# Fast attention path: value matmuls, head transposes and output-projection transposes split into halves and spread over more loop steps

A Trainium2 kernel in raw Bass, reviewed for correctness before it was run.

## The reference

~~~python
import numpy as np
import jax
import jax.numpy as jnp
def _softmax(x, axis=-1):
    return jax.nn.softmax(x, axis=axis)
def _gelu(x):
    return jax.nn.gelu(x, approximate=True)
def _silu(x):
    return jax.nn.silu(x)
def _sigmoid(x):
    return jax.nn.sigmoid(x)
def _layernorm(x, axis=-1, eps=1e-05):
    m = jnp.mean(x, axis=axis, keepdims=True)
    v = jnp.var(x, axis=axis, keepdims=True)
    return (x - m) / jnp.sqrt(v + eps)
def _scatter_add(tgt, idx, src, axis=0):
    return tgt.at[idx].add(src)
def _segment_sum(src, seg, n):
    return jax.ops.segment_sum(src, seg, n)
kernel_name = 'mk_prb_d1_jaxref_r8_c1e1c4'
def setup_inputs(seed: int=0):
    np.random.seed(seed)
    _w = jnp.asarray
    def _L0_attn_setup():
        import jax, jax.numpy as jnp
        import numpy as np
        D_MODEL = 128
        N_HEADS = 16
        HEAD_DIM = D_MODEL // N_HEADS
        D_LATENT = 32
        LAMBDA_DECAY = 0.01
        TIME_STEP = 0.01
        CLAMP = 10000.0
        def _reference_tuple_inner(x, Wq, Wk, Wv, Wo, W_down_kv, W_up_k, W_up_v):
            B, S, _ = x.shape
            q = x @ Wq
            k = x @ Wk
            v = x @ Wv
            latent_kv = (k + v) @ W_down_kv
            k_rec = latent_kv @ W_up_k
            v_rec = latent_kv @ W_up_v
            def heads(t):
                return t.reshape(B, S, N_HEADS, HEAD_DIM).transpose(0, 2, 1, 3)
            qh, kh, vh = (heads(q), heads(k_rec), heads(v_rec))
            scale = 1.0 / (jnp.sqrt(jnp.float32(D_MODEL)) + 1e-08)
            scores = jnp.einsum('bhqd,bhkd->bhqk', qh, kh) * scale
            scores = jnp.clip(jnp.nan_to_num(scores, nan=-1000000000.0), -CLAMP, CLAMP)
            idx = jnp.arange(S, dtype=jnp.float32)
            decay = jnp.exp(-LAMBDA_DECAY * TIME_STEP * jnp.abs(idx[:, None] - idx[None, :]))
            scores = scores * decay[None, None, :, :]
            scores = jnp.clip(jnp.nan_to_num(scores, nan=-1000000000.0), -CLAMP, CLAMP)
            attn = jax.nn.softmax(scores, axis=-1)
            out = jnp.einsum('bhqk,bhkd->bhqd', attn, vh)
            out = out.transpose(0, 2, 1, 3).reshape(B, S, D_MODEL)
            return (out @ Wo, latent_kv)
        key = jax.random.key(seed)
        ks = jax.random.split(key, 8)
        B, S = (2, 256)
        def w(k, i, o):
            return jax.random.normal(k, (i, o), dtype=jnp.float32) * 0.02
        return {'x': jax.random.normal(ks[0], (B, S, D_MODEL), dtype=jnp.float32), 'Wq': w(ks[1], D_MODEL, D_MODEL), 'Wk': w(ks[2], D_MODEL, D_MODEL), 'Wv': w(ks[3], D_MODEL, D_MODEL), 'Wo': w(ks[4], D_MODEL, D_MODEL), 'W_down_kv': w(ks[5], D_MODEL, D_LATENT), 'W_up_k': w(ks[6], D_LATENT, D_MODEL), 'W_up_v': w(ks[7], D_LATENT, D_MODEL)}
    _L0_attn_in = _L0_attn_setup()
    def _L0_ffn_setup():
        import jax, jax.numpy as jnp
        import numpy as np
        E = 8
        TOP_K = 2
        H = 128
        F = 512
        LN_EPS = 1e-12
        key = jax.random.key(seed)
        ks = jax.random.split(key, 9)
        s = lambda k, shape, scale: jax.random.normal(k, shape, dtype=jnp.float32) * scale
        return {'hidden_states': s(ks[0], (4, 256, H), 1.0), 'Wr': s(ks[1], (E, H), 0.02), 'br': jnp.zeros((E,), jnp.float32), 'W1': s(ks[2], (E, F, H), 0.02), 'b1': jnp.zeros((E, F), jnp.float32), 'W2': s(ks[3], (E, H, F), 0.02), 'b2': jnp.zeros((E, H), jnp.float32), 'ln_w': jnp.ones((H,), jnp.float32), 'ln_b': jnp.zeros((H,), jnp.float32)}
    _L0_ffn_in = _L0_ffn_setup()
    _d = {'L0_attn_x': _L0_attn_in['x'], 'L0_attn_Wq': _L0_attn_in['Wq'], 'L0_attn_Wk': _L0_attn_in['Wk'], 'L0_attn_Wv': _L0_attn_in['Wv'], 'L0_attn_Wo': _L0_attn_in['Wo'], 'L0_attn_W_down_kv': _L0_attn_in['W_down_kv'], 'L0_attn_W_up_k': _L0_attn_in['W_up_k'], 'L0_attn_W_up_v': _L0_attn_in['W_up_v'], 'L0_ffn_Wr': _L0_ffn_in['Wr'], 'L0_ffn_br': _L0_ffn_in['br'], 'L0_ffn_W1': _L0_ffn_in['W1'], 'L0_ffn_b1': _L0_ffn_in['b1'], 'L0_ffn_W2': _L0_ffn_in['W2'], 'L0_ffn_b2': _L0_ffn_in['b2'], 'L0_ffn_ln_w': _L0_ffn_in['ln_w'], 'L0_ffn_ln_b': _L0_ffn_in['ln_b']}
    _x0 = _d['L0_attn_x']
    _d['L0_attn_x'] = jax.random.normal(jax.random.fold_in(jax.random.key(seed), 1), (4, 512, 128), dtype=_x0.dtype)
    del _x0
    return _d
def reference(L0_attn_x, L0_attn_Wq, L0_attn_Wk, L0_attn_Wv, L0_attn_Wo, L0_attn_W_down_kv, L0_attn_W_up_k, L0_attn_W_up_v, L0_ffn_Wr, L0_ffn_br, L0_ffn_W1, L0_ffn_b1, L0_ffn_W2, L0_ffn_b2, L0_ffn_ln_w, L0_ffn_ln_b):
    def _L0_attn_ref(x, Wq, Wk, Wv, Wo, W_down_kv, W_up_k, W_up_v):
        import jax, jax.numpy as jnp
        import numpy as np
        D_MODEL = 128
        N_HEADS = 16
        HEAD_DIM = D_MODEL // N_HEADS
        D_LATENT = 32
        LAMBDA_DECAY = 0.01
        TIME_STEP = 0.01
        CLAMP = 10000.0
        def _reference_tuple_inner(x, Wq, Wk, Wv, Wo, W_down_kv, W_up_k, W_up_v):
            B, S, _ = x.shape
            q = x @ Wq
            k = x @ Wk
            v = x @ Wv
            latent_kv = (k + v) @ W_down_kv
            k_rec = latent_kv @ W_up_k
            v_rec = latent_kv @ W_up_v
            def heads(t):
                return t.reshape(B, S, N_HEADS, HEAD_DIM).transpose(0, 2, 1, 3)
            qh, kh, vh = (heads(q), heads(k_rec), heads(v_rec))
            scale = 1.0 / (jnp.sqrt(jnp.float32(D_MODEL)) + 1e-08)
            scores = jnp.einsum('bhqd,bhkd->bhqk', qh, kh) * scale
            scores = jnp.clip(jnp.nan_to_num(scores, nan=-1000000000.0), -CLAMP, CLAMP)
            idx = jnp.arange(S, dtype=jnp.float32)
            decay = jnp.exp(-LAMBDA_DECAY * TIME_STEP * jnp.abs(idx[:, None] - idx[None, :]))
            scores = scores * decay[None, None, :, :]
            scores = jnp.clip(jnp.nan_to_num(scores, nan=-1000000000.0), -CLAMP, CLAMP)
            attn = jax.nn.softmax(scores, axis=-1)
            out = jnp.einsum('bhqk,bhkd->bhqd', attn, vh)
            out = out.transpose(0, 2, 1, 3).reshape(B, S, D_MODEL)
            return (out @ Wo, latent_kv)
        return _reference_tuple_inner(x, Wq, Wk, Wv, Wo, W_down_kv, W_up_k, W_up_v)[0]
    def _L0_ffn_ref(hidden_states, Wr, br, W1, b1, W2, b2, ln_w, ln_b):
        import jax, jax.numpy as jnp
        import numpy as np
        E = 8
        TOP_K = 2
        H = 128
        F = 512
        LN_EPS = 1e-12
        bsz, seqlen, h = hidden_states.shape
        x = hidden_states.reshape(-1, h)
        logits = x @ Wr.T + br
        topk_vals, topk_idx = jax.lax.top_k(logits, TOP_K)
        topk_w = jax.nn.softmax(topk_vals, axis=-1)
        out = jnp.zeros_like(x)
        for e in range(E):
            cw = jnp.sum(topk_w * (topk_idx == e), axis=-1)
            y = jax.nn.gelu(x @ W1[e].T + b1[e], approximate=False) @ W2[e].T + b2[e]
            out = out + cw[:, None] * y
        z = out + x
        mu = jnp.mean(z, axis=-1, keepdims=True)
        var = jnp.mean(jnp.square(z - mu), axis=-1, keepdims=True)
        z = (z - mu) * jax.lax.rsqrt(var + LN_EPS) * ln_w + ln_b
        return z.reshape(bsz, seqlen, h)
    x = L0_attn_x
    xn = _layernorm(x, axis=-1)
    x = x + _L0_attn_ref(xn, L0_attn_Wq, L0_attn_Wk, L0_attn_Wv, L0_attn_Wo, L0_attn_W_down_kv, L0_attn_W_up_k, L0_attn_W_up_v) + _L0_ffn_ref(xn, L0_ffn_Wr, L0_ffn_br, L0_ffn_W1, L0_ffn_b1, L0_ffn_W2, L0_ffn_b2, L0_ffn_ln_w, L0_ffn_ln_b)
    return x
_drawn_inputs = setup_inputs
def setup_inputs(seed=0):
    import zlib
    import numpy as np
    out = dict(_drawn_inputs(seed))
    spreads = {'L0_ffn_br': (0.0, 0.1),
     'L0_ffn_b1': (0.0, 0.8),
     'L0_ffn_b2': (0.0, 0.511),
     'L0_ffn_ln_w': (1.0, 0.2),
     'L0_ffn_ln_b': (0.0, 0.323)}
    factors = {'L0_attn_Wq': 8.0,
     'L0_attn_Wk': 8.0,
     'L0_attn_Wv': 8.0,
     'L0_attn_Wo': 8.0,
     'L0_attn_W_down_kv': 8.0,
     'L0_attn_W_up_k': 8.0,
     'L0_attn_W_up_v': 8.0,
     'L0_ffn_W1': 2.927,
     'L0_ffn_W2': 2.674}
    for name, (base, spread) in spreads.items():
        noise = np.random.default_rng([zlib.crc32(name.encode()), seed]).standard_normal(out[name].shape)
        drawn = base * np.exp(spread * noise) if base else spread * noise
        out[name] = jnp.asarray(drawn.astype(out[name].dtype))
    for name, factor in factors.items():
        out[name] = (out[name] * factor).astype(out[name].dtype)
    return out
~~~

## The kernel before

This version passed the check below.

Parts that the change does not touch are left out, as marked.

~~~python
import concourse.bass as bass
from concourse import mybir
from contextlib import ExitStack
fp32 = mybir.dt.float32
bf16 = mybir.dt.bfloat16
i32 = mybir.dt.int32
ALU = mybir.AluOpType
ACT = mybir.ActivationFunctionType
AX = mybir.AxisListType
P = 128
B, S, D = 4, 512, 128
HEADS, HD = 16, 8
LATENT = 32
EXPERTS, F = 8, 512
QT = S // P
TILES = B * QT
PAIRS = B * HEADS
FC = F // P
CLAMP = 10000.0
SCALE = 1.0 / (float(D) ** 0.5 + 1e-8)
SLOTS = 2
SAFE = 64.0
GROUP = 4
GROUPS = PAIRS // GROUP
UNITS = 2 * PAIRS
DUOS = UNITS // 2
DUO_SLOTS = 4
SCORE_SLOTS = 3
OUT_BANK, TURN_BANK = 6, 7
OUTPUTS_AFTER, HEADS_AFTER, TURN_AFTER, NORMAL_AFTER = 4, 11, 13, 15
PARTS = 3
PRODUCTS = [(0, 0), (0, 1), (1, 0), (0, 2), (2, 0), (1, 1)]
ROW_STEP = 8
HEAD_ROWS = HD * ROW_STEP
COUPLES = HEADS // 2
RIGHT, LEFT, KEYS = 0, 1, 2
STACKED = len(PRODUCTS) * 16
SPLIT_STEPS = 10
TOP = 2
WORK = (TOP * TILES * P + EXPERTS * (P - 1)) // P
Y_PAIRS = (WORK + 1) // 2
PANEL = 2 * F + D + FC
VW = HD + 1
VL = D + EXPERTS
VL_TILES = 3
VL_BANKS = -(-TILES // VL_TILES)
ROUTED = (2 * VL_TILES, TILES)
X_SLOTS = 4
ROUNDER = 1.5 * 2.0 ** 30
HALF_TILE = (P - 1) / 2
HOT = 8
HOT_WIDE = P * HOT + WORK * TOP * TILES
UNIT = 2 * S
NORM_ROWS = 32
CHAIN = dict(identity=(0, D), wk=(D, 2 * D), wv=(2 * D, 3 * D), w_down=(3 * D, 3 * D + LATENT))
CHAIN_WIDE = 3 * D + LATENT
REST = {}
REST_WIDE = 0
# ... lines 59 to 63 left out
def build(nc, x_tiles, chain, w_up, w_router, rest, hot, weights, decay, fold, mend, out):
    with ExitStack() as ctx:
        def sb(name, shape, dt=fp32):
            return ctx.enter_context(nc.sbuf_tensor(name, shape, dt))
        def sem(name):
            return ctx.enter_context(nc.semaphore(name))
# ... lines 70 to 82 left out
        shared = sb("shared", [P, 8192])
        probs_fast = shared[:].rearrange("p (q c h n) -> p q c h n", q=DUO_SLOTS, c=2, h=2)
        x_rows = shared[:, 0:X_SLOTS * D].rearrange("p (a d) -> p a d", d=D)
        norm_test = shared[:, UNIT:UNIT + S]
# ... lines 87 to 124 left out
        kT_sb = sb("kT_sb", [D, TILES * P])
        v_sb = sb("v_sb", [P, TILES, HEADS, VW])
        attn = qT_sb[:].rearrange("p (t h d) -> p t h d", t=TILES, h=HEADS)
        fold_sb = sb("fold_sb", [P, 3, S])
# ... lines 129 to 143 left out
        starts_b = hot_b[:, P * HOT:HOT_WIDE].rearrange("p (j n) -> p j n", n=TOP * TILES)
        inv_fast = sb("inv_fast", [P, QT, GROUP, 1])
        stacked = sb("stacked", [P, 2, 3, COUPLES, S], bf16)
        stacked_words = stacked[:].rearrange("p b a j s -> p b (a j s)").bitcast(fp32)
# ... lines 148 to 166 left out
        ps = ctx.enter_context(nc.psum_tensor("ps", [P, 8, 512], fp32))
        q_scr = nc.dram_tensor("q_scr", (PAIRS, HD, S), fp32, kind="Internal").ap()
        k_scr = nc.dram_tensor("k_scr", (PAIRS, HD, S), fp32, kind="Internal").ap()
        xn_scr = nc.dram_tensor("xn_scr", (P * TILES, D), fp32, kind="Internal").ap()
        y_scr = nc.dram_tensor("y_scr", (P * WORK, D), fp32, kind="Internal").ap()
# ... lines 172 to 189 left out
        sel_ready, prefix_psum, rows_ready, tiles_hot, lanes_hot, source_psum, source_ready = (
            sem(n) for n in ("sel_ready", "prefix_psum", "rows_ready", "tiles_hot", "lanes_hot", "source_psum", "source_ready"))
        scores_ready, scores_read, max_ready, probs_ready = (
            sem(n) for n in ("scores_ready", "scores_read", "max_ready", "probs_ready"))
        probsT_psum, probsT_ready, attn_psum, attn_read = (
            sem(n) for n in ("probsT_psum", "probsT_ready", "attn_psum", "attn_read"))
        x_tile_in = [sem(f"x_tile_in{u}") for u in range(X_SLOTS)]
        y_out = [sem(f"y_out{u}") for u in range(2)]
        y_back = [sem(f"y_back{b}") for b in range(B)]
        xT_psum, xT_read, panel_ready, hT_psum, hidden_ready, y_psum, y_read = (
            sem(n) for n in ("xT_psum", "xT_read", "panel_ready", "hT_psum", "hidden_ready", "y_psum", "y_read"))
        combine_step, acc_ready = sem("combine_step"), sem("acc_ready")
        squares_ready, norms_psum, norms_read, checks_ready, checks_psum, flag_ready = (
            sem(n) for n in ("squares_ready", "norms_psum", "norms_read", "checks_ready", "checks_psum", "flag_ready"))
        parts_ready = [sem(f"{name}_parts_ready") for name in ("right", "left", "keys")]
        left_step = sem("left_step")
        rows_in = [[sem(f"{name}_rows_in{u}") for u in range(2)] for name in ("right", "left", "keys")]
        pool_step = sem("pool_step")
        fast_scores, fast_fixed, fast_probs, fast_used, fast_heads, fast_outT, fast_done, fast_step, out_clear = (
            sem(n) for n in ("fast_scores", "fast_fixed", "fast_probs", "fast_used", "fast_heads",
                             "fast_outT", "fast_done", "fast_step", "out_clear"))
        attnT_psum, attnT_ready, wo_psum, z_var, z_root, z_scaled, xb_step, rest_step, rest_ready, out_ready = (
            sem(n) for n in ("attnT_psum", "attnT_ready", "wo_psum", "z_var", "z_root", "z_scaled",
                             "xb_step", "rest_step", "rest_ready", "out_ready"))
        root_step = sem("root_step")
        STATS_AT = (62, 72, 86, 102)
        PROJECT_GROUPS = (9, 11, 13)
        PROJECT_AT = [TURN_AFTER + 2 * GROUP * group + 4 for group in PROJECT_GROUPS]
        LAST_TURN, LAST_ATTENTION, LAST_PROJECTION = (TURN_BANK, 0), (1, 2), (3, 4)
        HALF = S // 2
        MULTIPLY_AT = [n + 2 for n in PROJECT_AT]
        def score_bank(n):
            return 2 * ((n + 1) % SCORE_SLOTS)
        def batch_at(n, units, step=0):
            return units.index(n - step) if n - step in units else None
        def head_rows(ap, b):
            return ap[:, b * S:(b + 1) * S]
        def half_tiles(half):
            return slice(half * TILES // 2, (half + 1) * TILES // 2)
        def unit(n):
            duo, couple = divmod(n, 2)
            return duo // QT, duo % QT, couple
        def folding(tile):
            return RIGHT if tile < QT // 2 else LEFT
        def vl_place(t):
            return t // VL_TILES, t % VL_TILES * VL
        NORMS_AT, VERDICT_AT, CHECK_AT, FLAG_AT = 3, 6, 8, 10
        LEFT_AT = (10, 17, 24, 31)
        LEFT_STEPS = (0, 1, 3, 4, 6)
        FIRST_SPLIT_AT = 4
        Y_BANKS = (6, 7)
        block = ctx.enter_context(nc.Block())
        @block.gpsimd
        def _(pool):
            nc.gpsimd.memset(shift[0:1, 0:1], 1.0).then_inc(root_arg, 1)
            nc.gpsimd.memset(stacked_words[:, 0, :], 0.0).then_inc(rows_clear, 1)
            nc.gpsimd.memset(all_ones[:], 1.0).then_inc(ones_set, 1)
            nc.gpsimd.memset(v_sb[:, :, :, HD:VW], 1.0).then_inc(v_ones, 1)
            nc.gpsimd.memset(minus_half, -0.5).then_inc(xb_step, 1)
            pool.wait_ge(rest_in, 16)
# ... lines 250 to 254 left out
            def split_step(b, step):
                side, at = divmod(step, 5)
                kind, rows = ((RIGHT, qT_sb), (KEYS, kT_sb))[side]
                into, ready = parts[:, b % 2, kind], parts_ready[kind]
# ... lines 259 to 281 left out
            def split(b):
                for step in range(SPLIT_STEPS):
                    split_step(b, step)
            batch_tiles = lambda b: slice(b * QT, (b + 1) * QT)
            wide = lambda row: row.unsqueeze(1).to_broadcast([P, QT, D])
            def shift_again(b):
# ... lines 288 to 291 left out
            for i in range(WORK):
                if i >= X_SLOTS:
                    pool.wait_ge(xT_psum, i - X_SLOTS + 1)
                nc.gpsimd.indirect_dma_start(x_rows[:, i % X_SLOTS, :], None, xn_scr,
                                             bass.IndirectOffsetOnAxis(ap=source_i[:, i:i + 1], axis=0)).then_inc(x_tile_in[i % X_SLOTS], 16)
                step, odd = divmod(i - FIRST_SPLIT_AT, 2)
                if 0 <= step < SPLIT_STEPS and not odd:
                    split_step(0, step)
            def gather(b, n):
                t, c = b * QT + n // TOP, n % TOP
                at = c * TILES + t
                nc.gpsimd.indirect_dma_start(gathered[:, c, t, :], None, y_scr,
                                             bass.IndirectOffsetOnAxis(ap=y_row[:, at:at + 1], axis=0)).then_inc(y_back[b], 16)
            def combine_step_of(b, at):
# ... lines 306 to 392 left out
        def _(sp):
# ... lines 394 to 431 left out
            def store(tiles, count):
                sp.wait_ge(out_ready, count)
                sp.dma_start(out[:, tiles, :], z[:, tiles, :]).then_inc(stored, 16)
            with sp.If(fast == 1):
# ... lines 436 to 470 left out
        def _(pe):
            pe.wait_ge(chain_in, 3 * 16)
            nc.tensor.matmul(ps[0:LATENT, 0, 0:D], wdown, wkT, start=True, stop=False)
            nc.tensor.matmul(ps[0:LATENT, 0, 0:D], wdown, wvT, start=False, stop=True).then_inc(prep_psum, 1)
            pe.wait_ge(prep_copied, 1)
            nc.tensor.matmul(ps[:, 1, 0:2 * D], wlatT_sb[:], wup_sb[:], start=True, stop=True).then_inc(prep_psum, 1)
            def turn_tokens(b):
                pe.wait_ge(xn_ready, (b + 1) * QT // 2)
# ... lines 479 to 500 left out
            def project(b):
                tok = slice(b * S, (b + 1) * S)
                if b:
                    pe.wait_ge(qk_ready, 2 * b)
                nc.tensor.matmul(ps[:, 6, :], wq_cols, xnT[:, tok], start=True, stop=True)
                nc.tensor.matmul(ps[:, 7, :], wk_rec[:], xnT[:, tok], start=True, stop=True).then_inc(qk_psum, 1)
            def norms(round):
                pe.wait_ge(casts_ready, 1)
                pe.wait_ge(squares_ready, 4 * (round + 1))
                pe.wait_ge(v_ready, 3 + round)
                for n in range(4):
                    last = nc.tensor.matmul(ps[NORM_ROWS * n:NORM_ROWS * (n + 1), 2 + round, :], ones_b[:], squares[:, 4 * round + n, :],
                                            start=True, stop=True)
                last.then_inc(norms_psum, 1)
# ... lines 515 to 520 left out
            tiles = ps[:, 0, 0:(TILES + 1) * EXPERTS].rearrange("p (t e) -> p t e", e=EXPERTS)
            nc.tensor.matmul(tiles[:, 0, :], below_b[:], sel[:, 0, :], start=True, stop=True, skip_group_check=True)
            for t in range(TILES):
                last = nc.tensor.matmul(tiles[:, t + 1:, :], all_ones[:], sel[:, t:t + 1, :].to_broadcast([P, TILES - t, EXPERTS]),
                                        start=(t == 0), stop=(t == TILES - 1), skip_group_check=True)
                if t == 0:
                    nc.tensor.matmul(tiles[:, 1:TILES, :], below_b[:], sel[:, 1:, :], start=False, stop=False, skip_group_check=True)
            last.then_inc(prefix_psum, 1)
            project(1)
# ... lines 530 to 533 left out
            for n in range(TOP * TILES):
                if n % HOT == 0:
                    pe.wait_ge(lanes_hot, n // HOT + 1)
                last = nc.tensor.matmul(ps[:, 1, 0:2 * WORK], lane_hot[:, n // HOT, :, n % HOT],
                                        tile_hot[:, 1:3, :, n].rearrange("p a j -> p (a j)"),
                                        start=(n == 0), stop=(n == TOP * TILES - 1))
# ... lines 540 to 542 left out
            def turn_places(i):
# ... lines 544 to 546 left out
                else:
                    pe.wait_ge(xT_read, i - 1)
                nc.tensor.transpose(ps[:, 4 + i % 2, 0:P], x_rows[:, i % X_SLOTS, :], ident).then_inc(xT_psum, 1)
            def widen(i):
                s = i % 2
# ... lines 552 to 557 left out
                for c in range(FC):
                    last = nc.tensor.matmul(ps[:, s, c * P:(c + 1) * P], panel[:, i % 4, c * P:(c + 1) * P], x_cols[:, s, :],
                                            start=True, stop=True)
                last.then_inc(hT_psum, 1)
            def narrow(i):
                pe.wait_ge(hidden_ready, i + 1)
                if i < 2:
                    pe.wait_ge(qk_ready, 2 * B)
                else:
                    pe.wait_ge(y_read, i - 1)
                for c in range(FC):
                    last = nc.tensor.matmul(ps[:, Y_BANKS[i % 2], 0:D], hidden[:, i % 2, c, :], panel[:, i % 4, F + c * D:F + (c + 1) * D],
                                            start=(c == 0), stop=(c == FC - 1))
                last.then_inc(y_psum, 1)
            for n in range(WORK + 1):
                if n == 1:
                    widen(0)
                if n < WORK:
                    turn_places(n)
                if n >= 2:
                    widen(n - 1)
                if 2 <= n < WORK:
                    narrow(n - 2)
                if n == NORMS_AT:
                    norms(1)
                if n == CHECK_AT:
                    pe.wait_ge(checks_ready, 1)
                    nc.tensor.transpose(ps[0:1, 2, 0:P], verdict[:, 0:1], ident)
                    nc.tensor.transpose(ps[0:1, 2, P:P + NORM_ROWS], verdict[0:NORM_ROWS, 1:2], ident[0:NORM_ROWS, 0:NORM_ROWS]).then_inc(checks_psum, 1)
            def turn_attention(b):
                for t in range(QT):
                    last = nc.tensor.transpose(ps[:, TURN_BANK, t * P:(t + 1) * P],
                                               attn[:, b * QT + t, :, :].rearrange("p h d -> p (h d)"), ident)
                last.then_inc(attnT_psum, 1)
            def project_attention(b):
                pe.wait_ge(attnT_ready, b + 1)
                for t in range(QT):
                    last = nc.tensor.matmul(ps[:, TURN_BANK, t * D:(t + 1) * D], attnT[:, b * QT + t, :], wo_sb,
                                            start=True, stop=True)
                last.then_inc(wo_psum, 1)
            pe.wait_ge(flag_ready, 1)
            fast = pe.value_load(flag[0:1, 0:1], min_val=0, max_val=1)
            with pe.If(fast == 1):
                def scores(n):
                    group, tile, couple = unit(n)
                    b, pair = divmod(2 * group + couple, COUPLES)
                    fold = folding(tile)
                    if n % (UNITS // B) == 0:
                        for kind in (RIGHT, KEYS):
                            pe.wait_ge(rows_in[kind][b % 2], (b // 2 + 1) * STACKED)
                    elif n % (UNITS // B) == QT:
                        pe.wait_ge(rows_in[LEFT][b % 2], (b // 2 + 1) * STACKED)
                    if n >= SCORE_SLOTS:
                        pe.wait_ge(fast_probs, n - SCORE_SLOTS + 1)
                    elif n == 1:
                        pe.wait_ge(xT_read, WORK)
                    for head in range(2):
                        rows = slice(head * HEAD_ROWS, (head + 1) * HEAD_ROWS)
                        last = nc.tensor.matmul(ps[:, score_bank(n) + head, :], stacked[rows, b % 2, KEYS, pair, tile * P:(tile + 1) * P],
                                                stacked[rows, b % 2, fold, pair, :], start=True, stop=True)
                    last.then_inc(fast_scores, 1)
                def outputs(duo):
                    group, tile, _ = unit(2 * duo)
                    pe.wait_ge(fast_probs, 2 * (duo + 1))
                    if tile == 0:
                        if group:
                            pe.wait_ge(fast_heads, group)
                        else:
                            pe.wait_ge(v_ones, 1)
                            pe.wait_ge(out_clear, 1)
                    for g in range(GROUP):
                        b, h = divmod(group * GROUP + g, HEADS)
                        last = nc.tensor.matmul(ps[32 * g:32 * g + VW, OUT_BANK, :], v_sb[:, b * QT + tile, h, :],
                                                probs_fast[:, duo % DUO_SLOTS, g // 2, g % 2, :],
                                                start=tile == 0, stop=tile == QT - 1, skip_group_check=True)
                    last.then_inc(fast_used, 1)
                def turn(group):
                    pe.wait_ge(fast_heads, group + 1)
                    if group:
                        pe.wait_ge(fast_done, group)
                    if group - 1 in PROJECT_GROUPS:
                        pe.wait_ge(out_ready, PROJECT_GROUPS.index(group - 1) + 1)
                    for t in range(QT):
                        last = nc.tensor.transpose(ps[:, TURN_BANK, t * P:(t + 1) * P], out_heads[:, t * P:(t + 1) * P], ident)
                    last.then_inc(fast_outT, 1)
                scores(0)
                narrow(WORK - 2)
                scores(1)
                narrow(WORK - 1)
                for n in range(UNITS + 4 * GROUP):
                    if 2 <= n < UNITS:
                        scores(n)
                    duo, odd = divmod(n - OUTPUTS_AFTER, 2)
                    if 0 <= duo < DUOS and not odd:
                        outputs(duo)
                    group, at = divmod(n - TURN_AFTER, 2 * GROUP)
                    if 0 <= group < GROUPS - 1 and at == 0:
                        turn(group)
                    if (b := batch_at(n, PROJECT_AT)) is not None:
                        pe.wait_ge(fast_done, PROJECT_GROUPS[b] + 1)
                        turn_attention(b)
                    if (b := batch_at(n, MULTIPLY_AT)) is not None:
                        project_attention(b)
                for half in range(2):
                    pe.wait_ge(fast_heads, GROUPS + half)
                    if half == 0:
                        pe.wait_ge(fast_done, GROUPS - 1)
                    for t in (2 * half, 2 * half + 1):
                        last = nc.tensor.transpose(ps[:, LAST_TURN[half], t * P:(t + 1) * P], out_heads[:, t * P:(t + 1) * P], ident)
                    last.then_inc(fast_outT, 1)
                for half in range(2):
                    pe.wait_ge(fast_done, GROUPS + half)
                    for t in (2 * half, 2 * half + 1):
                        last = nc.tensor.transpose(ps[:, LAST_ATTENTION[half], t * P:(t + 1) * P],
                                                   attn[:, TILES - QT + t, :, :].rearrange("p h d -> p (h d)"), ident)
                    last.then_inc(attnT_psum, 1)
                for half in range(2):
                    pe.wait_ge(attnT_ready, B + half)
                    for t in (2 * half, 2 * half + 1):
                        last = nc.tensor.matmul(ps[:, LAST_PROJECTION[half], t * D:(t + 1) * D], attnT[:, TILES - QT + t, :], wo_sb,
                                                start=True, stop=True)
                    last.then_inc(wo_psum, 1)
            with pe.Else():
                narrow(WORK - 2)
                narrow(WORK - 1)
                pe.wait_ge(y_read, WORK)
                def pair_scores(pair, u, t):
                    s = t % SLOTS
                    nc.tensor.matmul(ps[:, s, :], q_head[:, u, t * P:(t + 1) * P], k_head[:, u, :],
                                     start=True, stop=True).then_inc(scores_ready, 1)
                def transposes(s):
                    for k in range(QT):
                        last = nc.tensor.transpose(ps[:, 2 + s, k * P:(k + 1) * P], probs[:, s, k * P:(k + 1) * P], ident[:])
                    last.then_inc(probsT_psum, 1)
                def pair_outputs(b, h, s):
                    for k in range(QT):
                        last = nc.tensor.matmul(ps[:, 4 + s, 0:HD], probsT[:, s, k * P:(k + 1) * P],
                                                v_sb[:, bass.ds(b * QT + k, 1), bass.ds(h, 1), 0:HD], start=(k == 0), stop=(k == QT - 1))
                    last.then_inc(attn_psum, 1)
                with pe.Fori(0, B) as b, pe.Fori(0, HEADS // SLOTS) as m:
# ... lines 698 to 709 left out
                for b in range(B):
                    if b:
                        pe.wait_ge(out_ready, b)
                    turn_attention(b)
                    project_attention(b)
        @block.scalar
        def _(act):
# ... lines 717 to 749 left out
            def keep_values(bank):
                first, count = bank * VL_TILES, min(VL_TILES, TILES - bank * VL_TILES)
                nc.scalar.copy(v_sb[:, first:first + count, :, 0:HD],
                               ps[:, bank, 0:count * VL].rearrange("p (k w) -> p k w", w=VL)[:, :, 0:D].rearrange(
                                   "p k (h d) -> p k h d", h=HEADS)).then_inc(v_ready, 1)
# ... lines 755 to 798 left out
            def copy_attention(b):
                act.wait_ge(attnT_psum, b + 1)
                nc.scalar.copy(attnT[:, b * QT:(b + 1) * QT, :],
                               ps[:, TURN_BANK, :].rearrange("p (t f) -> p t f", t=QT)).then_inc(attnT_ready, 1)
            act.wait_ge(flag_ready, 1)
            fast = act.value_load(flag[0:1, 0:1], min_val=0, max_val=1)
            with act.If(fast == 1):
                for n in range(UNITS):
# ... lines 807 to 812 left out
                    if duo >= DUO_SLOTS and couple == 0:
                        act.wait_ge(fast_used, duo - DUO_SLOTS + 1)
                    nc.scalar.activation(probs_fast[:, duo % DUO_SLOTS, couple, :, :], ps[:, score_bank(n):score_bank(n) + 2, :],
                                         ACT.Exp).then_inc(fast_probs, 1)
                for half in range(2):
                    tiles = slice(2 * half, 2 * half + 2)
                    act.wait_ge(attnT_psum, B + half)
                    nc.scalar.copy(attnT[:, TILES - QT + tiles.start:TILES - QT + tiles.stop, :],
                                   ps[:, LAST_ATTENTION[half], :].rearrange("p (t f) -> p t f", t=QT)[:, tiles, :]).then_inc(attnT_ready, 1)
# ... lines 822 to 834 left out
        def _(v):
            steps = [0]
            def then(ins, signal=dve):
                steps[0] += signal is dve
                ins.then_inc(signal, 1)
                v.wait_ge(signal, steps[0] if signal is dve else 1)
            def input_stats(b):
                v.wait_ge(x_in[b], 16)
# ... lines 843 to 845 left out
            def input_variance(half):
# ... lines 847 to 849 left out
                then(last)
                nc.vector.tensor_scalar(newton[:, 1, at], mv[:, at, 1], 1e-5, None, ALU.add).then_inc(var_ready, 1)
            def input_root(half):
                at = half_tiles(half)
# ... lines 854 to 895 left out
            for part, tiles in enumerate((slice(0, ROUTED[0]), slice(ROUTED[0], TILES))):
                v.wait_ge(vl_psum, part + 1)
                if part == 0:
                    add_router_bias(slice(0, 2), VL_TILES).then_inc(logits_ready, 1)
                else:
                    add_router_bias(slice(VL_BANKS - 1, VL_BANKS), TILES - (VL_BANKS - 1) * VL_TILES)
                    add_router_bias(slice(2, VL_BANKS - 1), VL_TILES).then_inc(logits_ready, 1)
                v.wait_ge(logits_ready, part + 1)
                top_one(tiles, logits[:, tiles, :], top[:, 0, tiles], first[:, tiles, :])
# ... lines 905 to 1000 left out
            for n in range(WORK):
# ... lines 1002 to 1009 left out
                if n == FLAG_AT:
                    decide()
                for b, start in enumerate(LEFT_AT):
                    if n - start in LEFT_STEPS:
                        split_left(b, LEFT_STEPS.index(n - start))
            def token_stats(b):
                v.wait_ge(acc_ready, b + 1)
# ... lines 1017 to 1019 left out
            def token_variance(b):
# ... lines 1021 to 1023 left out
                then(last)
                nc.vector.tensor_scalar(newton[:, 0, tiles[0]:tiles[-1] + 1], mv[:, tiles[0]:tiles[-1] + 1, 1], 1e-12, None,
                                        ALU.add).then_inc(z_var, 1)
            def add_projection(b):
                tiles = slice(b * QT, (b + 1) * QT)
                v.wait_ge(wo_psum, b + 1)
                v.wait_ge(rest_ready, b + 1)
                nc.vector.tensor_tensor(z[:, tiles, :], ps[:, TURN_BANK, :].rearrange("p (t d) -> p t d", d=D), z[:, tiles, :],
                                        ALU.add).then_inc(out_ready, 1)
            fast = v.value_load(flag[0:1, 0:1], min_val=0, max_val=1)
            steps_before = steps[0]
            with v.If(fast == 1):
                v.wait_ge(fold_in, 2 * 16)
                def mend(n):
                    _, tile, _ = unit(n)
                    if folding(tile) == RIGHT:
                        queries, mends = slice(0, (tile + 1) * P), slice((1 - tile) * P, 2 * P)
                    else:
                        queries, mends = slice(tile * P, S), slice(2 * P, (6 - tile) * P)
                    v.wait_ge(fast_scores, n + 1)
                    both = ps[:, score_bank(n):score_bank(n) + 2, queries]
                    nc.vector.tensor_tensor(both, both, mend_sb[:, mends].unsqueeze(1).to_broadcast([P, 2, mends.stop - mends.start]),
                                            ALU.mult).then_inc(fast_fixed, 1)
                def heads(group):
                    v.wait_ge(fast_used, QT * (group + 1))
                    if group:
                        v.wait_ge(fast_outT, group)
                    nc.vector.tensor_copy(out_heads[:], ps[:, OUT_BANK, :]).then_inc(fast_heads, 1)
                def normalise(group):
                    b, h = divmod(group * GROUP, HEADS)
                    v.wait_ge(fast_outT, group + 1)
                    turned = ps[:, TURN_BANK, :].rearrange("p (t g w) -> p t g w", t=QT, g=GROUP)
                    nc.vector.reciprocal(inv_fast[:], turned[:, :, :, HD:VW]).then_inc(fast_step, 1)
                    v.wait_ge(fast_step, group + 1)
                    nc.vector.tensor_tensor(attn[:, b * QT:(b + 1) * QT, h:h + GROUP, :], turned[:, :, :, 0:HD],
                                            inv_fast[:].to_broadcast([P, QT, GROUP, HD]), ALU.mult).then_inc(fast_done, 1)
                def keep_attention(b):
                    v.wait_ge(attnT_psum, b + 1)
                    nc.vector.tensor_copy(attnT[:, b * QT:(b + 1) * QT, :],
                                          ps[:, TURN_BANK, :].rearrange("p (t f) -> p t f", t=QT)).then_inc(attnT_ready, 1)
                add_bias(WORK - 2)
                mend(0)
                add_bias(WORK - 1)
                mend(1)
                v.wait_ge(y_read, WORK)
                nc.vector.memset(ps[:, OUT_BANK, :], 0.0).then_inc(out_clear, 1)
                for n in range(UNITS + 4 * GROUP):
                    group, at = divmod(n - HEADS_AFTER, 2 * GROUP)
                    if 0 <= group < GROUPS - 1 and at == 0:
                        heads(group)
                    if 2 <= n < UNITS:
                        mend(n)
                    group, at = divmod(n - NORMAL_AFTER, 2 * GROUP)
                    if 0 <= group < GROUPS - 1 and at == 0:
                        normalise(group)
                    if (b := batch_at(n, STATS_AT)) is not None:
                        token_stats(b)
                    if (b := batch_at(n, STATS_AT, 1)) is not None:
                        token_variance(b)
                    if (b := batch_at(n, PROJECT_AT, 1)) is not None:
                        keep_attention(b)
                    if (b := batch_at(n, MULTIPLY_AT, 1)) is not None:
                        add_projection(b)
                v.wait_ge(fast_used, QT * GROUPS)
                v.wait_ge(fast_outT, GROUPS - 1)
                for half in range(2):
                    queries = slice(half * HALF, (half + 1) * HALF)
                    nc.vector.tensor_copy(out_heads[:, queries], ps[:, OUT_BANK, queries]).then_inc(fast_heads, 1)
                for half in range(2):
                    tiles = slice(2 * half, 2 * half + 2)
                    v.wait_ge(fast_outT, GROUPS + half)
                    turned = ps[:, LAST_TURN[half], :].rearrange("p (t g w) -> p t g w", t=QT, g=GROUP)[:, tiles]
                    nc.vector.reciprocal(inv_fast[:, tiles], turned[:, :, :, HD:VW]).then_inc(fast_step, 1)
                    v.wait_ge(fast_step, GROUPS + half)
                    nc.vector.tensor_tensor(attn[:, TILES - QT + tiles.start:TILES - QT + tiles.stop, HEADS - GROUP:HEADS, :],
                                            turned[:, :, :, 0:HD], inv_fast[:, tiles].to_broadcast([P, 2, GROUP, HD]),
                                            ALU.mult).then_inc(fast_done, 1)
                v.wait_ge(rest_ready, B)
                for half in range(2):
                    tiles = slice(TILES - QT + 2 * half, TILES - QT + 2 * half + 2)
                    v.wait_ge(wo_psum, B + half)
                    nc.vector.tensor_tensor(z[:, tiles, :], ps[:, LAST_PROJECTION[half], :].rearrange("p (t d) -> p t d", d=D)[:, 2 * half:2 * half + 2, :],
                                            z[:, tiles, :], ALU.add).then_inc(out_ready, 1)
            with v.Else():
                add_bias(WORK - 2)
                add_bias(WORK - 1)
                v.wait_ge(decay_in, 16)
                base = 0
                LOOP = 3
                with v.Fori(0, B) as b, v.Fori(0, HEADS) as h:
                    n = b * HEADS + h
                    for t in range(QT):
# ... lines 1116 to 1123 left out
                        v.wait_ge(gen_step, step * LOOP + (base + 2))
                        nc.vector.tensor_scalar(neg_max[:, s:s + 1], row_max[:, s:s + 1], -1.0, None, ALU.mult).then_inc(max_ready, 1)
                        v.wait_ge(probs_ready, step + 1)
                        nc.vector.reciprocal(inv_sum[:, s:s + 1], row_sum[:, s:s + 1]).then_inc(gen_step, 1)
                        v.wait_ge(gen_step, step * LOOP + (base + 3))
                        v.wait_ge(attn_psum, step + 1)
                        nc.vector.tensor_scalar(attn[:, bass.ds(b * QT + t, 1), bass.ds(h, 1), :], ps[:, 4 + s, 0:HD].unsqueeze(1).unsqueeze(1), inv_sum[:, s:s + 1], None,
                                                ALU.mult).then_inc(attn_read, 1)
                steps[0] = steps_before
# ... lines 1133 to 1137 left out
NAMES = ["L0_attn_x", "L0_attn_Wq", "L0_attn_Wk", "L0_attn_Wv", "L0_attn_Wo", "L0_attn_W_down_kv",
         "L0_attn_W_up_k", "L0_attn_W_up_v", "L0_ffn_Wr", "L0_ffn_br", "L0_ffn_W1", "L0_ffn_b1",
         "L0_ffn_W2", "L0_ffn_b2", "L0_ffn_ln_w", "L0_ffn_ln_b"]
def kernel(**inputs):
# ... lines 1142 to 1155 left out
    columns = dict(
        wq=by_dim(wq), wo=wo, b_router=spread(b_r), ln_w=spread(ln_w), ln_b=spread(ln_b),
        below=np.triu(np.ones((P, P), np.float32), 1), place=lanes[:, None],
        earlier=spread((experts[None, :] < experts[:, None]).astype(np.float32)),
        starts=spread(np.arange(WORK) * P),
        tile_of=spread(np.tile(np.arange(TILES), TOP)),
        head_ones=np.eye(HEADS, NORM_ROWS, dtype=np.float32)[by_dim(np.repeat(np.arange(HEADS), HD)[None])[0]],
        ranking=spread(EXPERTS - experts))
    at = np.arange(S, dtype=np.float32)
    hot = np.concatenate([np.repeat(-lanes, HOT), np.repeat(np.arange(WORK) * P, TOP * TILES)]).astype(np.float32)
    hot = (hot.view(np.uint32) >> 16).astype(np.uint16).view(np.float32)
    arrays = {
# ... lines 1168 to 1173 left out
        "weights": np.concatenate([
            w1.transpose(2, 0, 1),
            w2.reshape(EXPERTS, D, FC, P).transpose(3, 0, 2, 1).reshape(P, EXPERTS, FC * D),
            np.broadcast_to(b2[None], (P, EXPERTS, D)),
            b1.reshape(EXPERTS, FC, P).transpose(2, 0, 1)], axis=2),
        "decay": np.exp(np.float32(-0.01 * 0.01) * np.abs(at[:, None] - at[None, :])),
# ... lines 1180 to 1185 left out
    aps = [nc.dram_tensor(n, a.shape, mybir.dt.from_np(a.dtype), kind="ExternalInput").ap() for n, a in arrays.items()]
    out = nc.dram_tensor("out", (P, TILES, D), fp32, kind="ExternalOutput").ap()
# ... lines 1188 to 1191 left out
~~~

## The change

The change breaks the tensor engine's long bursts in the fast attention loop into smaller pieces, so that score matmuls for later units interleave more evenly with value, transpose and projection work. Each duo's value matmuls are issued as two 256-query halves at the steps in `OUTPUTS_AT`, and `turn` and `turn_attention` each run as two pairs of tiles on consecutive steps. The head, turn, normalise, keep and multiply offsets move by a step or so to follow the new schedule. Each semaphore still rises once per complete piece of work.

~~~diff
--- before.py
+++ after.py
@@ -26,9 +26,10 @@
 DUOS = UNITS // 2
 DUO_SLOTS = 4
 SCORE_SLOTS = 3
 OUT_BANK, TURN_BANK = 6, 7
-OUTPUTS_AFTER, HEADS_AFTER, TURN_AFTER, NORMAL_AFTER = 4, 11, 13, 15
+HEADS_AFTER, TURN_AFTER, NORMAL_AFTER = 12, 14, 16
+OUTPUTS_AT = (5, 6, 7, 7, 8, 9, 10, 11)
 PARTS = 3
 PRODUCTS = [(0, 0), (0, 1), (1, 0), (0, 2), (2, 0), (1, 1)]
 ROW_STEP = 8
 HEAD_ROWS = HD * ROW_STEP
@@ -213,12 +214,12 @@
                              "xb_step", "rest_step", "rest_ready", "out_ready"))
         root_step = sem("root_step")
         STATS_AT = (62, 72, 86, 102)
         PROJECT_GROUPS = (9, 11, 13)
-        PROJECT_AT = [TURN_AFTER + 2 * GROUP * group + 4 for group in PROJECT_GROUPS]
+        PROJECT_AT = [NORMAL_AFTER + 2 * GROUP * group + 1 for group in PROJECT_GROUPS]
         LAST_TURN, LAST_ATTENTION, LAST_PROJECTION = (TURN_BANK, 0), (1, 2), (3, 4)
         HALF = S // 2
-        MULTIPLY_AT = [n + 2 for n in PROJECT_AT]
+        MULTIPLY_AT = [n + 3 for n in PROJECT_AT]
         def score_bank(n):
             return 2 * ((n + 1) % SCORE_SLOTS)
         def batch_at(n, units, step=0):
             return units.index(n - step) if n - step in units else None
@@ -583,13 +584,14 @@
                 if n == CHECK_AT:
                     pe.wait_ge(checks_ready, 1)
                     nc.tensor.transpose(ps[0:1, 2, 0:P], verdict[:, 0:1], ident)
                     nc.tensor.transpose(ps[0:1, 2, P:P + NORM_ROWS], verdict[0:NORM_ROWS, 1:2], ident[0:NORM_ROWS, 0:NORM_ROWS]).then_inc(checks_psum, 1)
-            def turn_attention(b):
-                for t in range(QT):
+            def turn_attention(b, tiles=range(QT)):
+                for t in tiles:
                     last = nc.tensor.transpose(ps[:, TURN_BANK, t * P:(t + 1) * P],
                                                attn[:, b * QT + t, :, :].rearrange("p h d -> p (h d)"), ident)
-                last.then_inc(attnT_psum, 1)
+                if QT - 1 in tiles:
+                    last.then_inc(attnT_psum, 1)
             def project_attention(b):
                 pe.wait_ge(attnT_ready, b + 1)
                 for t in range(QT):
                     last = nc.tensor.matmul(ps[:, TURN_BANK, t * D:(t + 1) * D], attnT[:, b * QT + t, :], wo_sb,
@@ -615,48 +617,55 @@
                         rows = slice(head * HEAD_ROWS, (head + 1) * HEAD_ROWS)
                         last = nc.tensor.matmul(ps[:, score_bank(n) + head, :], stacked[rows, b % 2, KEYS, pair, tile * P:(tile + 1) * P],
                                                 stacked[rows, b % 2, fold, pair, :], start=True, stop=True)
                     last.then_inc(fast_scores, 1)
-                def outputs(duo):
+                def outputs(duo, half):
                     group, tile, _ = unit(2 * duo)
+                    queries = slice(half * HALF, (half + 1) * HALF)
                     pe.wait_ge(fast_probs, 2 * (duo + 1))
-                    if tile == 0:
+                    if tile == 0 and half == 0:
                         if group:
                             pe.wait_ge(fast_heads, group)
                         else:
                             pe.wait_ge(v_ones, 1)
                             pe.wait_ge(out_clear, 1)
                     for g in range(GROUP):
                         b, h = divmod(group * GROUP + g, HEADS)
-                        last = nc.tensor.matmul(ps[32 * g:32 * g + VW, OUT_BANK, :], v_sb[:, b * QT + tile, h, :],
-                                                probs_fast[:, duo % DUO_SLOTS, g // 2, g % 2, :],
+                        last = nc.tensor.matmul(ps[32 * g:32 * g + VW, OUT_BANK, queries], v_sb[:, b * QT + tile, h, :],
+                                                probs_fast[:, duo % DUO_SLOTS, g // 2, g % 2, queries],
                                                 start=tile == 0, stop=tile == QT - 1, skip_group_check=True)
-                    last.then_inc(fast_used, 1)
-                def turn(group):
-                    pe.wait_ge(fast_heads, group + 1)
-                    if group:
-                        pe.wait_ge(fast_done, group)
-                    if group - 1 in PROJECT_GROUPS:
-                        pe.wait_ge(out_ready, PROJECT_GROUPS.index(group - 1) + 1)
-                    for t in range(QT):
+                    if half:
+                        last.then_inc(fast_used, 1)
+                def turn(group, half):
+                    if half == 0:
+                        pe.wait_ge(fast_heads, group + 1)
+                        if group:
+                            pe.wait_ge(fast_done, group)
+                        if group - 1 in PROJECT_GROUPS:
+                            pe.wait_ge(out_ready, PROJECT_GROUPS.index(group - 1) + 1)
+                    for t in (2 * half, 2 * half + 1):
                         last = nc.tensor.transpose(ps[:, TURN_BANK, t * P:(t + 1) * P], out_heads[:, t * P:(t + 1) * P], ident)
-                    last.then_inc(fast_outT, 1)
+                    if half:
+                        last.then_inc(fast_outT, 1)
                 scores(0)
                 narrow(WORK - 2)
                 scores(1)
                 narrow(WORK - 1)
                 for n in range(UNITS + 4 * GROUP):
                     if 2 <= n < UNITS:
                         scores(n)
-                    duo, odd = divmod(n - OUTPUTS_AFTER, 2)
-                    if 0 <= duo < DUOS and not odd:
-                        outputs(duo)
+                    for piece, after in enumerate(OUTPUTS_AT):
+                        group, at = divmod(n - after, 2 * GROUP)
+                        if 0 <= group < GROUPS and at == 0:
+                            outputs(QT * group + piece // 2, piece % 2)
                     group, at = divmod(n - TURN_AFTER, 2 * GROUP)
-                    if 0 <= group < GROUPS - 1 and at == 0:
-                        turn(group)
+                    if 0 <= group < GROUPS - 1 and at < 2:
+                        turn(group, at)
                     if (b := batch_at(n, PROJECT_AT)) is not None:
                         pe.wait_ge(fast_done, PROJECT_GROUPS[b] + 1)
-                        turn_attention(b)
+                        turn_attention(b, (0, 1))
+                    if (b := batch_at(n, PROJECT_AT, 1)) is not None:
+                        turn_attention(b, (2, 3))
                     if (b := batch_at(n, MULTIPLY_AT)) is not None:
                         project_attention(b)
                 for half in range(2):
                     pe.wait_ge(fast_heads, GROUPS + half)
@@ -1079,9 +1088,9 @@
                     if (b := batch_at(n, STATS_AT)) is not None:
                         token_stats(b)
                     if (b := batch_at(n, STATS_AT, 1)) is not None:
                         token_variance(b)
-                    if (b := batch_at(n, PROJECT_AT, 1)) is not None:
+                    if (b := batch_at(n, PROJECT_AT, 2)) is not None:
                         keep_attention(b)
                     if (b := batch_at(n, MULTIPLY_AT, 1)) is not None:
                         add_projection(b)
                 v.wait_ge(fast_used, QT * GROUPS)
~~~

## The check

The check is the build for the chip, then a run in the instruction-level simulator with its race detector on. The run must end, and the outputs must be finite and agree with the reference within bounds. The ways it can end:

A. it passes
B. a data race: two accesses to the same memory (SBUF, PSUM or DRAM) that nothing orders, a PSUM bank conflict among them
C. a semaphore race: a wait that different increments can meet, or an increment or clear that is not ordered with a wait and can change what the wait sees
D. deadlock or hang: instructions wait on each other for ever, whether the build finds the cycle, the simulator stops, or the run times out
E. NaN or inf turns up in an output or on the way
F. wrong values: finite, but they differ from the reference by more than the check allows
G. a read of memory that was never written or still holds another tile's data, or an access out of bounds
H. the build refuses the kernel: no space, an operand or instruction that the hardware rules do not allow, or a check of the builder such as low-precision accumulation
I. the chip stops the program with an error

## The review, before the run

**PSUM accumulation in `OUT_BANK` (least trusted).** Before, one matmul per head and key tile covered all 512 query columns. `start=tile == 0` opened one accumulation group per 32-partition quadrant. Now `outputs(duo, half)` writes `ps[32 * g:32 * g + VW, OUT_BANK, queries]` in 256-column halves, and both halves keep `start=tile == 0`.

The Trainium skill's PSUM page says that a starting matmul clears the written bits of the whole 2 KiB bank in the quadrants it touches, not only of the columns it writes. A later non-starting matmul overwrites wherever the bit is clear.

The issue order for one group, from `OUTPUTS_AT = (5, 6, 7, 7, 8, 9, 10, 11)`, is:
- Step 8g+5: tile 0, half 0, start. Columns 0:256 are written and their bits set.
- Step 8g+6: tile 0, half 1, start. All bits in the bank and quadrant are cleared, then columns 256:512 are written and their bits set. The data in 0:256 stays, but its bits are now clear.
- Step 8g+7: tile 1, half 0, no start. The bits are clear, so tile 1's product replaces tile 0's.
- Step 8g+7: tile 1, half 1, no start. This adds correctly.
- Tiles 2 and 3 add correctly in both halves.

Queries 0–255 of every head and batch therefore lose keys 0–127. The ones column of `v_sb` goes through the same matmul, so numerator and denominator both lose them. The result is a finite softmax over 384 keys.

Size of the error: with the weights scaled by 8, scores have a spread near 1.9 and values near 4. The softmax rests on few keys, and dropping a quarter of them moves the attention output by a sizeable fraction. After `Wo` the change is of order one. `skip_group_check=True` silences the group check, and the simulator follows the written bits.

**`fast_used`.** It rises once per duo, on half 1 only, so it reaches 64. Exp of unit 8g+2k+8 needs duo 4g+k finished. Those finish at steps 8g+6, +7, +9 and +11, and no score before those steps depends on that exp. No cycle.

**`fast_probs` before outputs.** Duo 4g+3 starts at 8g+10 and needs unit 8g+7. For every group but the last, `scores(8g+10)` already waited for that unit; in the last group the `fast_probs` wait in `outputs` itself covers it. Safe.

**`OUT_BANK` reuse.** `heads(g)` at 8g+12 waits `fast_used, QT * (group + 1)`, which the last half 1 raises at 8g+11. The next group's first piece at 8g+13 waits `fast_heads, group`. Half 1 follows on the same in-order engine. Safe.

**`out_heads`.** `heads` waits `fast_outT, group`, now raised by the second half of `turn` at 8g+15. Safe.

**`TURN_BANK`.** Half 0 of `turn` carries all the waits and half 1 follows in order. `normalise(g)` at 8g+16 waits for the increment at 8g+15.

The projection steps are still 89, 105 and 121. For batch 0:
- Transposes run at 89 and 90, after `fast_done` reaches 10.
- `keep_attention` runs at 91, the multiply at 92 and `add_projection` at 93.
- `turn(10)` at 94 waits `out_ready` 1.

The other two batches have the same gaps, ending with `turn(14)` at 126. No bank conflict.

**`attnT_psum`.** It is raised only when `QT - 1 in tiles`, so once per batch in the loop. The `Else` path uses the default range and is unchanged.

**Loop ends.** Group 15's last piece is at step 131, below 144. The tail still expects 15 head and normalise rounds, then two halves. The counts match.

**Shapes.** Both operands use the same 256-column slice inside one bank. No uninitialised read: `out_clear` still precedes the first output.

A: 6%
B: 2%
C: 1%
D: 1%
E: 1%
F: 87%
G: 1%
H: 1%
I: 0%

Forecast: F

## The result

The version gave wrong values.

~~~text
output 0 (4, 512, 128): relative error 1.708e-01 (under 2e-2 is asked for); farthest at (2, 207, 91): 4.495271682739258 for -3.824310779571533
~~~

## The repair

A later version passed the same check. Against the failing version:

~~~diff
--- before.py
+++ after.py
@@ -626,19 +626,19 @@
                         if group:
                             pe.wait_ge(fast_heads, group)
                         else:
                             pe.wait_ge(v_ones, 1)
                             pe.wait_ge(out_clear, 1)
                     for g in range(GROUP):
                         b, h = divmod(group * GROUP + g, HEADS)
                         last = nc.tensor.matmul(ps[32 * g:32 * g + VW, OUT_BANK, queries], v_sb[:, b * QT + tile, h, :],
                                                 probs_fast[:, duo % DUO_SLOTS, g // 2, g % 2, queries],
-                                                start=tile == 0, stop=tile == QT - 1, skip_group_check=True)
+                                                start=tile == 0 and half == 0, stop=tile == QT - 1, skip_group_check=True)
                     if half:
                         last.then_inc(fast_used, 1)
                 def turn(group, half):
                     if half == 0:
                         pe.wait_ge(fast_heads, group + 1)
                         if group:
                             pe.wait_ge(fast_done, group)
                         if group - 1 in PROJECT_GROUPS:
                             pe.wait_ge(out_ready, PROJECT_GROUPS.index(group - 1) + 1)
~~~

## Why

The fault is in `outputs(duo, half)`. For each head slot `g`, a duo's value product is issued as two matmuls of 256 columns, into `ps[32 * g:32 * g + VW, OUT_BANK, queries]`. Both halves of tile 0 carry `start=tile == 0`.

A starting matmul clears the written bits of the whole bank in the quadrant it touches. It does not stop at the columns it writes. Head slot `g` owns quadrant `32 * g`, so slots do not disturb one another, but the two halves of one slot share bank and quadrant.

Counting group 0 from `OUTPUTS_AT = (5, 6, 7, 7, 8, 9, 10, 11)`:

- Step 5, tile 0 half 0, start: columns 0:256 are written and their bits set.
- Step 6, tile 0 half 1, start: the bits of all 512 columns are cleared, then 256:512 are written and set. Columns 0:256 keep tile 0's data with clear bits.
- Step 7, tile 1 half 0, no start: the bits are clear, so tile 1's product replaces tile 0's.
- Step 7, tile 1 half 1: adds onto tile 0, as intended.
- Steps 8 to 11, tiles 2 and 3: both halves add.

Every later group repeats this eight steps on. For queries in columns 0:256, keys 0 to 127 drop out of both the weighted sum and the ones column that supplies the denominator. What remains is a proper softmax over 384 keys: finite, plausible and wrong. No access is unordered and no count is off, so nothing stops the run before the outputs are compared.

The message reports a relative error of 1.708e-01 against a limit of 2e-2. Its farthest point is (2, 207, 91), and query 207 lies in the first half, where the damage should be. The faulty lines sit in the branch `with pe.If(fast == 1):`. Since a change there alone turned the check, the run must have taken that branch.

The version before used one matmul per head and key tile over all 512 columns. Its only start per quadrant and group cleared the bits of just the columns it then wrote, so the same expression was right.

The repair changes one line, to `start=tile == 0 and half == 0`. Half 0 still clears the bank and quadrant, including the bits of columns 256:512 left set by the previous group. Half 1 of tile 0 then finds clear bits and overwrites stale data without a start. All later tiles find set bits in both halves and add.

This holds because half 0 is issued first on the same engine, and in the lines shown no other matmul enters bank 6 between the two. It cures the accumulation rather than quieting a check: `skip_group_check=True` stands unchanged, and the comparison now passes.

The rest of the change survives into the passing version: the split of `turn` and `turn_attention`, the moved `HEADS_AFTER`, `TURN_AFTER`, `NORMAL_AFTER` and `MULTIPLY_AT`, the rewritten `PROJECT_AT`, and the single `fast_used` increment on half 1. None of it has to do with the fault.

The evidence does not show how the error spreads over queries. One farthest point agrees with the first half being wrong but does not prove that the second half was right. An elementwise comparison by query half would settle it (not run).

## On a chip

Yes, it would do harm on a trn2 chip: the first half of the queries would silently lose the first key tile, with no error raised. This rests on the Trainium skill's PSUM page, which records as measured that a second start in the same bank and quadrant makes the first group's next matmul overwrite its partial sum. The kernel itself was not run on a chip.

## The review in hindsight

The review was right in letter and in cause. The deciding step was to ask what a start clears once the output is narrower than the bank, and then to list the pieces in issue order and follow the bits through tiles 0 and 1. That gave "tile 1's product replaces tile 0's" for half 0 only, and the prediction that queries 0–255 lose keys 0–127. The farthest point at query 207 fits this.

It also saw that the ones column takes the same path, which pointed to a finite wrong result rather than NaN. It noted that `skip_group_check=True` silences the group check. Its estimate of a change of order one rested on the size of scores and values, and the run did exceed the bound.

The repair kept every semaphore and step offset that it had counted as safe, so those closures stand as well. It did not state the one-line remedy, though its table of steps leads straight to it.

## What to carry to other kernels

When one accumulating matmul is split by columns inside a PSUM bank, look again at every start flag: a start clears the written bits of the whole bank in its quadrants, so while the pieces' accumulations are open at once, only the first matmul issued there may carry it. The other pieces should rely on the cleared bits to overwrite. Where `skip_group_check=True` is set, write out the bits after each matmul in issue order, because in the run above only the comparison with the reference caught the mistake.
